# A change to a kernel

A Trainium2 kernel in raw Bass. Each change is traced through the code before it is run; then its result is given, and at the end why.

## The inputs

From the reference program:

~~~python
kernel_name = 'mk_rec_standalone_d1_rec_r8_67ad18'
~~~

The reference program's inputs, by name, type and shape:

~~~text
r_coords: float32 [2048, 10, 2]
r_region_idx: int32 [2048, 10]
r_poi_idx: int32 [2048, 10]
r_car_idx: int32 [2048]
r_week_idx: int32 [2048]
r_time_idx: int32 [2048]
L0_rec_region_tbl: float32 [1250, 8]
L0_rec_poi_tbl: float32 [64, 4]
L0_rec_car_tbl: float32 [62500, 16]
L0_rec_week_tbl: float32 [7, 3]
L0_rec_time_tbl: float32 [1440, 8]
L0_rec_W_rp: float32 [12, 32]
L0_rec_b_rp: float32 [32]
L0_rec_W_co: float32 [2, 8]
L0_rec_b_co: float32 [8]
L0_rec_conv_w: float32 [3, 40, 32]
L0_rec_conv_b: float32 [32]
L0_rec_Wih0: float32 [1024, 59]
L0_rec_Whh0: float32 [1024, 256]
L0_rec_bih0: float32 [1024]
L0_rec_bhh0: float32 [1024]
L0_rec_Wih1: float32 [1024, 256]
L0_rec_Whh1: float32 [1024, 256]
L0_rec_bih1: float32 [1024]
L0_rec_bhh1: float32 [1024]
L0_rec_W1: float32 [256, 512]
L0_rec_b1: float32 [512]
L0_rec_W2: float32 [512, 1024]
L0_rec_b2: float32 [1024]
L0_rec_W3: float32 [1024, 512]
L0_rec_b3: float32 [512]
~~~

## The kernel

This version passes the check below. Parts that the changes do not touch are left out, as marked.

~~~python
from contextlib import ExitStack
import concourse.bass as bass
from concourse import mybir
F32 = mybir.dt.float32
F32R = mybir.dt.float32r
F16 = mybir.dt.float16
BF16 = mybir.dt.bfloat16
I32 = mybir.dt.int32
ALU = mybir.AluOpType
ACT = mybir.ActivationFunctionType
AX = mybir.AxisListType
P = 128
NCOL = 512
# ... lines 14 to 16 left out
DMA = 16
# ... lines 18 to 20 left out
SCALE_FROM = (127 + 14 + 127) * EXP_ONE
UNSCALE_BY = 14 * EXP_ONE
# ... lines 23 to 28 stand in the diff
    def __init__(self, layer, t, counts, bank0, before, slots=None, first=False, last=False, batch=None,
                 x_part=None):
        self.layer, self.t, self.first, self.last = layer, t, first, last
# ... lines 32 to 39 left out
        self.before = before
# ... lines 41 to 51 left out
    def tile(self, t):
        return self.tiles + (8 * t - 2 if t else 0)
# ... lines 54 to 58 left out
def make_cell(base, layer, t, bank0, before, last_t):
    x_part = {(0, 0): 0, (0, 1): 1, (0, 2): 1}.get((layer, t))
    return Cell(layer, t, base.counts(layer, t), bank0, before, first=(t == 0), last=(layer == 1 and t == last_t),
                batch=base.batch, x_part=x_part)
def opening_cells(steps):
    base = Base(0, steps, plain)
    first = make_cell(base, 0, 0, 0, None, steps - 1)
    first.opening = True
# ... lines 67 to 73 stand in the diff
    tiles = 8 * steps - 2
    def cell(base, layer, t, bank0, before):
        return "cell", make_cell(base, layer, t, bank0, before, last_t)
# ... lines 77 to 87 stand in the diff
        yield cell(base, 1, 2, bank, (0, base.tile(4)))
        with eng.Fori(0, steps - 6) as u:
# ... lines 90 to 93 left out
            yield "cell", Cell(0, t, (tile + 8, half + 2, rec + 2, half + 2), bank, (1, tile), slots=(odd, even),
                               batch=n, x_part=2)
            yield "cell", Cell(1, None, (tile, half, rec, rec + 2), bank, (0, tile + 16), slots=(even, odd))
        yield cell(base, 0, last_t - 1, bank, (1, base.tile(last_t - 2)))
# ... lines 98 to 108 left out
        before = (0, base.tiles + tiles)
        if following:
            yield "emb_gates", n + 1, 1
            after = Base(n + 1, steps, reg)
# ... lines 113 to 115 left out
            bank = (bank + 6) % 4
            before = (0, after.tile(1))
            yield "emb_gates", n + 1, 2
            yield cell(base, 1, last_t, bank, before)
            yield cell(after, 0, 1, bank, (1, base.tiles + tiles))
# ... lines 121 to 126 stand in the diff
    yield from body(nbatch - 1, False)
def build(nc, d):
    B, T, _ = d["r_coords"].shape
    REG, D_REG = d["region_tbl"].shape
    POI, D_POI = d["poi_tbl"].shape
    CAR, D_CAR = d["car_tbl"].shape
    WEEK, D_WEEK = d["week_tbl"].shape
# ... lines 134 to 136 left out
    TAPS, D_NV, D_CONV = d["conv_w"].shape
    D_FEAT = D_REG + D_POI + 2
    D_EMB = D_CAR + D_WEEK + D_TIME
    D_X = D_CONV + D_EMB
    GATES, H = d["Whh0"].shape
    HK = H // P
    M = GATES // P
    D1, D2, D3 = d["W1"].shape[1], d["W2"].shape[1], d["W3"].shape[1]
    K1, K2, O = D1 // P, D2 // P, D3 // P
    STEPS = T - TAPS + 1
    NB = B // NCOL
    GR = NCOL // P
# ... lines 149 to 154 left out
    HALF = NCOL // 2
    assert HK == 2 and M == 8 and CH == 2 and D_RP + D_CO == D_NV and D_CONV == Q and D_EMB <= Q
# ... lines 157 to 162 stand in the diff
        def sem(name):
            return ctx.enter_context(nc.semaphore(name))
# ... lines 165 to 169 left out
        coords = sb("coords", [P, NB * GR, T * 2], F32)
        feat = sb("feat", [P, GR, T, D_FEAT], F32)
        emb = sb("emb", [P, GR, 4, Q], F32)
        with ExitStack() as before_chunks:
            poi_all = sb("poi_all", [P, NCOL // SIDES, T], I32, before_chunks)
# ... lines 175 to 181 left out
        emb_tanh = sb("emb_tanh", [P, NCOL], F32)
        emb_in = sb("emb_in", [P, NCOL], F32R)
# ... lines 184 to 188 left out
        b_head = sb("b_head", [P, D3], F32)
# ... lines 190 to 192 left out
        gate_bias = sb("gate_bias", [P, 2, M], F32)
        unscale = sb("unscale", [P, 2, M], F32)
        ident = sb("ident", [P, P], F32)
        before_first = sb("before_first", [P, 1], F32)
        b3_row = sb("b3_row", [P, D3], F32)
        b12 = sb("b12", [P, K2], F32)
# ... lines 199 to 205 stand in the diff
        with ExitStack() as early:
            PAD = (WIN - TAPS) * D_FEAT
            proj_nat = sb("proj_nat", [BIAS_AT + 1, TAPS * D_NV + 1], F32, early)
            proj_t = sb("proj_t", [TAPS * D_NV, PAD + TAPS * D_FEAT + PAD], F32, early)
            proj_bias = sb("proj_bias", [TAPS * D_NV + 1, 1], F32, early)
            conv_w = sb("conv_w", [TAPS * D_NV + 1, TT, D_CONV], F32, early)
# ... lines 212 to 217 stand in the diff
            poi_part = sb("poi_part", [P, 3, D_POI], BF16, early)
            poi_block = sb("poi_block", [P, SIDES, 3, D_POI], BF16, early)
            poi_number = sb("poi_number", [P, 2], F32, early)
            week_tbl = sb("week_tbl", [P, WEEK, D_WEEK], F32, early)
# ... lines 222 to 245 left out
            w12_t = sb("w12_t", [P, K2, H + 1], F32, before_layer1)
        layer_buffers(1)
        with ExitStack() as before_head:
            w3 = sb("w3", [P, K2, D3], F32, before_head)
        h_last = sb("h_last", [P, 2, HK, NCOL], F32R)
        y = sb("y", [P, GR, D3], F32)
        acc = ctx.enter_context(nc.psum_tensor("acc", [P, 4, NCOL], F32))
        aux = ctx.enter_context(nc.psum_tensor("aux", [P, 4, NCOL], F32))
        first_idx_in, small_idx_in, later_idx_in = sem("first_idx_in"), sem("small_idx_in"), sem("later_idx_in")
        coords_in, later_coords_in = sem("coords_in"), sem("later_coords_in")
# ... lines 256 to 267 stand in the diff
        small_zeroed, small_step, small_ready = sem("small_zeroed"), sem("small_step"), sem("small_ready")
# ... lines 269 to 274 left out
        poi_part_step, poi_part_put, poi_block_put = sem("poi_part_step"), sem("poi_part_put"), sem("poi_block_put")
# ... lines 276 to 282 stand in the diff
        wx_acc, wx_hi_put, wx_lo_put = sem("wx_acc"), sem("wx_hi_put"), sem("wx_lo_put")
        emb_copied = sem("emb_copied")
        proj_turned, proj_put = sem("proj_turned"), sem("proj_put")
        band_acc, band_put = sem("band_acc"), sem("band_put")
        conv_bias_acc, conv_bias_put = sem("conv_bias_acc"), sem("conv_bias_put")
        w1_turned, w1_put = sem("w1_turned"), sem("w1_put")
        w12_acc, w12_put = sem("w12_acc"), sem("w12_put")
        head_acc, head_hi_put, head_low_put = sem("head_acc"), sem("head_hi_put"), sem("head_low_put")
# ... lines 291 to 296 stand in the diff
        emb_gates_acc, emb_gates_put = sem("emb_gates_acc"), sem("emb_gates_put")
        conv_acc = sem("conv_acc")
        relu_done, neg_done, tanh_done = sem("relu_done"), sem("neg_done"), sem("tanh_done")
# ... lines 300 to 304 left out
        gate_acc, gate_act = both("gate_acc"), both("gate_act")
# ... lines 306 to 311 left out
        OPENING_TILES = 6
        OWN_STEPS = (WIN, T - WIN)
        tables = {"region": d["region_tbl"], "poi": d["poi_tbl"], "car": d["car_tbl"], "time": d["time_tbl"]}
        EMB_PARTS = [[(j, g, i) for i, g in enumerate((GATE_I, GATE_G, GATE_O))] for j in range(HK)]
        EMB_PARTS.append([(j, GATE_F, 2 * j) for j in range(HK)])
# ... lines 317 to 323 stand in the diff
            return ((n * 3 + HALVES_DMAS) * DMA, (n * 3 * (TT - 1) + PAIR * HALVES_DMAS) * DMA,
# ... lines 325 to 347 left out
        def _(sp):
            def load(out, src, loaded):
                sp.dma_start(out, src, allow_slow_non_contiguous=True).then_inc(loaded, DMA)
# ... lines 351 to 356 left out
            load(w1_nat[:, :, :], d["W1"].rearrange("(a p) n -> p a n", p=P), w1_in)
            w2_rows = d["W2"].rearrange("(k p) n -> p k n", p=P)
# ... lines 359 to 380 stand in the diff
            load(coords[:, GR:NB * GR, :], coord_rows[:, GR:NB * GR, :], later_coords_in)
# ... lines 382 to 405 left out
        def _(pool):
# ... lines 407 to 433 left out
            for n in range(NB):
# ... lines 435 to 444 left out
                def gather_steps(begin, end, poi, landed):
                    for t in range(begin, end):
                        for g in range(GR):
                            gather("region", feat[:, g, t, 0:D_REG], idx["region"][:, n * GR + g, t:t + 1], landed)
                            if poi:
                                gather("poi", feat[:, g, t, D_REG:D_REG + D_POI],
                                       idx["poi"][:, n * GR + g, t:t + 1], landed)
                def copy_coords():
                    nc.gpsimd.tensor_copy(feat[:, :, :, D_REG + D_POI:D_FEAT],
                                          coords[:, n * GR:(n + 1) * GR, :].rearrange("p g (t c) -> p g t c", c=2)
                                          ).then_inc(coords_put, 1)
# ... lines 456 to 461 left out
                def copy_emb():
# ... lines 463 to 467 left out
                    pool.wait_ge(emb_rows_in, (n + 1) * (2 * GR * DMA))
                    nc.gpsimd.tensor_copy(emb[:, :, 1:4, :],
                                          emb[:, :, 0, :].unsqueeze(2).to_broadcast([P, GR, 3, Q])
                                          ).then_inc(emb_copied, 1)
# ... lines 472 to 485 stand in the diff
                        gather_steps(t, t + 1, False, landed)
                        pool.wait_ge(landed, (t - (PAIR_WIN if t < WIN else WIN) + 1) * GR * DMA)
# ... lines 488 to 506 left out
        def _(act):
            def load(out, src, loaded):
                act.dma_start(out, src, allow_slow_non_contiguous=True).then_inc(loaded, DMA)
# ... lines 510 to 521 left out
            load(conv_w[0:TAPS * D_NV, :, :], d["conv_w"].rearrange("k i (s o) -> (k i) s o", s=1)
                 .to_broadcast([TAPS * D_NV, TT, D_CONV]), conv_w_in)
            load(conv_w[TAPS * D_NV:TAPS * D_NV + 1, :, :], d["conv_b"].rearrange("(a s o) -> a s o", a=1, s=1)
# ... lines 525 to 531 stand in the diff
                nc.scalar.copy(proj_t[:, PAD:PAD + TAPS * D_FEAT], aux[0:TAPS * D_NV, 1, 0:TAPS * D_FEAT]
                               ).then_inc(proj_put, 1)
                nc.scalar.copy(proj_bias[:, :], aux[0:TAPS * D_NV + 1, 1, BIAS_AT:BIAS_AT + 1]).then_inc(proj_put, 1)
# ... lines 535 to 539 left out
            def put_w12(m):
                bank = acc[:, (m + 2) % 4, :]
                act.wait_ge(w12_acc, m + 1)
                nc.scalar.copy(w12_t[:, m, :], bank[:, 0:H + 1]).then_inc(w12_put, 1)
            def put_wh_hi(i, begin=0, end=len(QUARTERS)):
                for a in range(begin, end):
                    k, q = QUARTERS[a]
                    act.wait_ge(wh_acc, 4 * i + a + 1)
                    nc.scalar.copy(wh[:, i, HI, k, q * NCOL:(q + 1) * NCOL], aux[:, WH_BANKS[i][a], :]
                                   ).then_inc(wh_hi_put, 1)
# ... lines 550 to 555 left out
            def put_head_hi(a):
                act.wait_ge(head_acc, a + 1)
                nc.scalar.copy(w_head[:, HI, a, :], acc[:, 2 + a, :]).then_inc(head_hi_put, 1)
            def put_turned(out, source, ready, count, put):
                act.wait_ge(ready, count)
                nc.scalar.copy(out, source).then_inc(put, 1)
            def elu_parts(chunk, cols):
                act.wait_ge(conv_acc, chunk + 1)
                if is_first(chunk):
                    act.wait_ge(conv_bias_put, 2)
                else:
                    act.wait_ge(conv_lo_put, chunk)
                nc.scalar.activation(neg_part[:, cols], aux[:, 3, cols], ACT.Relu,
                                     bias=conv_bias_neg[:, 0:1], scale=-1.0).then_inc(neg_done, 1)
                nc.scalar.activation(relu_part[:, cols], aux[:, 3, cols], ACT.Relu,
                                     bias=conv_bias[:, 0:1]).then_inc(relu_done, 1)
# ... lines 572 to 574 left out
            def emb_tanhs(n, source):
                act.wait_ge(emb_turned, n + 1)
# ... lines 577 to 582 stand in the diff
                    nc.scalar.copy(emb_gates[:, g * HK + j, :], aux[:, bank, :]).then_inc(emb_gates_put, 1)
            def cell_acts(s):
                layer = s.layer
                for j in range(HK):
                    if layer == 1:
                        act.wait_ge(h_done[1], ahead + s.half + j - 1)
                    for g in s.gates:
# ... lines 590 to 593 left out
                        else:
                            act.wait_ge(gate_acc[layer], count)
                            source = acc[:, s.bank(j, g), :]
                        m = g * HK + j
                        nc.scalar.activation(gates[layer][:, j, g, :], source,
                                             ACT.Tanh if g == GATE_G else ACT.Sigmoid,
                                             bias=gate_bias[:, layer, m:m + 1],
                                             scale=unscale[:, layer, m:m + 1]).then_inc(gate_act[layer], 1)
# ... lines 602 to 604 left out
            for b in range(2):
# ... lines 606 to 619 stand in the diff
            put_wh_hi(0, 3, 4)
# ... lines 621 to 638 stand in the diff
                    n, c = stage[1:]
# ... lines 640 to 649 left out
        def _(dve):
# ... lines 651 to 655 left out
            nc.vector.memset(one_col[:, :], 1.0).then_inc(one_ready, 1)
# ... lines 657 to 683 left out
            def week_lookup():
                rows = [P, NB * GR, D_WEEK, WEEK]
                dve.wait_ge(small_put, 1)
                dve.wait_ge(week_number_ready, 1)
                nc.vector.tensor_tensor(week_hot[:, :, :], small_idx[:, DAY_AT:DAY_AT + NB * GR].unsqueeze(2)
                                        .to_broadcast([P, NB * GR, WEEK]),
                                        week_number[:, :].unsqueeze(1).to_broadcast([P, NB * GR, WEEK]),
                                        ALU.is_equal).then_inc(week_step, 1)
                dve.wait_ge(week_step, 1)
                dve.wait_ge(week_tbl_in, DMA)
                nc.vector.tensor_tensor(week_part[:, :, :, :], week_hot[:, :, :].unsqueeze(2).to_broadcast(rows),
                                        week_tbl[:, :, :].rearrange("p w d -> p d w").unsqueeze(1).to_broadcast(rows),
                                        ALU.mult).then_inc(week_step, 1)
                dve.wait_ge(week_step, 2)
                nc.vector.tensor_reduce(week_rows[:, :, :], week_part[:, :, :, :], AX.X, ALU.add
                                        ).then_inc(week_put, 1)
            def row_maxima(i):
                dve.wait_ge(w_in[i], DMA)
                nc.vector.tensor_reduce(row_max[:, i, :], w_nat[i][:, :, :], AX.X, ALU.max,
                                        apply_absolute_value=True).then_inc(row_max_done, 1)
# ... lines 704 to 727 left out
            def put_wh_lo(i, begin=0, end=len(QUARTERS)):
                for a in range(begin, end):
                    k, q = QUARTERS[a]
                    cols = slice(q * NCOL, (q + 1) * NCOL)
                    dve.wait_ge(wh_hi_put, 4 * i + a + 1)
                    nc.vector.tensor_tensor(wh[:, i, LO, k, cols], aux[:, WH_BANKS[i][a], :], wh[:, i, HI, k, cols],
                                            ALU.subtract).then_inc(wh_lo_put, 1)
            def put_wx_lo():
                for b in range(4):
                    out, rows = (wx, 3 * Q) if b < 2 else (we, 4 * Q)
                    cols = slice(b % 2 * NCOL, (b % 2 + 1) * NCOL)
                    dve.wait_ge(wx_hi_put, b + 1)
                    nc.vector.tensor_tensor(out[2 * Q:rows, cols], aux[2 * Q:rows, WX_BANKS[b], :],
                                            out[2 * Q:rows, cols].bitcast(F32), ALU.subtract).then_inc(wx_lo_put, 1)
            def put_band():
                dve.wait_ge(band_acc, 1)
                nc.vector.tensor_copy(conv_band[:, :], aux[0:KF, 0, 0:P]).then_inc(band_put, 1)
            def put_conv_bias():
                dve.wait_ge(conv_bias_acc, 1)
                nc.vector.tensor_copy(conv_bias[:, :], aux[:, 1, P:P + 1]).then_inc(conv_bias_put, 1)
# ... lines 748 to 764 stand in the diff
            def put_head_lo(a):
                dve.wait_ge(head_hi_put, a + 1)
# ... lines 767 to 773 stand in the diff
                nc.vector.tensor_scalar(poi_hot[:, 1, :, :], poi_all[:, :, :], float(-POI), poi_number[:, 1:2],
                                        ALU.max, ALU.is_equal).then_inc(poi_step, 1)
                dve.wait_ge(poi_step, 2)
                nc.vector.tensor_tensor(poi_hot[:, 0, :, :], poi_hot[:, 0, :, :], poi_hot[:, 1, :, :], ALU.add
                                        ).then_inc(poi_hot_put, 1)
            def poi_parts():
                dve.wait_ge(poi_tbl_in, SIDES * DMA)
                rest = poi_tbl
                for k in range(3):
                    nc.vector.tensor_copy(poi_part[:, k, :], rest[:, :] if k == 0 else poi_rest[:, k - 1, :]
                                          ).then_inc(poi_part_put, 1)
                    if k < 2:
                        dve.wait_ge(poi_part_put, k + 1)
                        nc.vector.tensor_tensor(poi_rest[:, k, :], rest[:, :] if k == 0 else poi_rest[:, k - 1, :],
                                                poi_part[:, k, :], ALU.subtract).then_inc(poi_part_step, 1)
                        dve.wait_ge(poi_part_step, k + 1)
                dve.wait_ge(block_zeroed, 1)
                dve.wait_ge(poi_part_put, 3)
                for side in range(SIDES):
                    rows = slice(side * POI, (side + 1) * POI)
                    nc.vector.tensor_copy(poi_block[rows, side, :, :], poi_part[rows, :, :]).then_inc(poi_block_put, 1)
            def put_poi():
# ... lines 796 to 803 left out
                for side in range(SIDES):
                    nc.vector.tensor_tensor(feat[:, side * groups:(side + 1) * groups, :, D_REG:D_REG + D_POI],
                                            poi_sum[:, :, side, :].rearrange("p (g t) f -> p g t f", g=groups),
                                            rows[:, :, side, 0, :].rearrange("p (g t) f -> p g t f", g=groups),
                                            ALU.add).then_inc(poi_put, 1)
            def elu(chunk, cols, out, free):
# ... lines 810 to 813 left out
                nc.vector.reciprocal(neg_part[:, cols], neg_part[:, cols]).then_inc(elu_step, 1)
                dve.wait_ge(elu_step, chunk * 4 + 2)
                nc.vector.scalar_tensor_tensor(neg_part[:, cols], tanh_part[:, cols], 2.0, neg_part[:, cols],
                                               ALU.mult, ALU.mult).then_inc(elu_step, 1)
                dve.wait_ge(elu_step, chunk * 4 + 3)
                dve.wait_ge(relu_done, chunk + 1)
# ... lines 820 to 825 left out
                nc.vector.tensor_copy(conv_hi[:, c, to], relu_part[:, cols]).then_inc(conv_hi_put, 1)
                dve.wait_ge(conv_hi_put, chunk + 1)
                nc.vector.tensor_tensor(conv_lo[:, c, to], relu_part[:, cols], conv_hi[:, c, to].bitcast(F32),
# ... lines 829 to 835 stand in the diff
                    nc.vector.tensor_tensor(emb_in[rows, :], emb_tanh[rows, :], emb_in[rows, :].bitcast(F32),
                                            ALU.subtract).then_inc(emb_ready, 1)
            def add_embeddings(s, j, g):
                dve.wait_ge(gate_acc[0], s.tile + s.place(j, g) + 1)
                nc.vector.tensor_tensor(gates[0][:, j, g, :], acc[:, s.bank(j, g), :], emb_gates[:, g * HK + j, :],
                                        ALU.add).then_inc(gate_sum, 1)
            def sums(s, j):
                dve.wait_ge(emb_gates_put, s.batch * M + EMB_BEFORE[j + 1])
                for g in s.gates:
                    add_embeddings(s, j, g)
            def update_c(s, layer, j):
# ... lines 847 to 849 left out
                if layer == 0 and not s.first:
                    if s.opens_f:
                        dve.wait_ge(emb_gates_put, (s.batch + 1) * M)
                    for g in s.gates[0:-1]:
                        add_embeddings(s, j, g)
                dve.wait_ge(gate_act[layer], tile + 2)
# ... lines 856 to 888 left out
            def cell(s):
# ... lines 890 to 906 left out
                else:
# ... lines 908 to 910 left out
                    if not s.leaves:
# ... lines 912 to 954 stand in the diff
                    split_emb(stage[1])
# ... lines 956 to 972 left out
        def _(pe):
            def product_w12(m):
                pe.wait_ge(w2_in[m // 4], DMA)
                if m == 1:
                    pe.wait_ge(small_put, 1)
                if m >= 4:
                    pe.wait_ge(w12_put, m - 3)
                for k in range(K1):
                    mm = nc.tensor.matmul(acc[:, (m + 2) % 4, 0:H + 1], w2[:, k, m * P:(m + 1) * P], w1_t[:, k, :],
                                          start=(k == 0), stop=(k == K1 - 1))
                mm.then_inc(w12_acc, 1)
            def turn_wh(i, free, begin=0):
                layer = 0 if i == 0 else 1
                if begin == 0:
                    pe.wait_ge(w_in[i], DMA)
                    pe.wait_ge(diag_ready[layer], (1, M)[layer])
                for a, ready in enumerate(free, begin):
                    k, q = QUARTERS[a]
                    pe.wait_ge(*ready)
                    for b in range(4):
                        m = 4 * q + b
                        mm = nc.tensor.matmul(aux[:, WH_BANKS[i][a], b * P:(b + 1) * P],
                                              w_nat[i][:, m, k * P:(k + 1) * P], diag[layer][:, m, :],
                                              start=True, stop=True)
                    mm.then_inc(wh_acc, 1)
            def turn_wx(free):
                pe.wait_ge(wx_copied, 3)
                pe.wait_ge(diag_ready[0], 1)
                for b in range(4):
                    first_copy, copies = (0, 3) if b < 2 else (3, 4)
                    pe.wait_ge(*free[b])
                    for i in range(4):
                        m = b % 2 * 4 + i
                        mm = nc.tensor.matmul(aux[0:copies * Q, WX_BANKS[b], i * P:(i + 1) * P],
                                              wx_rep[:, m, first_copy:first_copy + copies, :]
                                              .rearrange("p c k -> p (c k)"), diag[0][:, m, :],
                                              start=True, stop=True)
                    mm.then_inc(wx_acc, 1)
# ... lines 1011 to 1014 left out
            def turn_proj():
                rows, cols = BIAS_AT + 1, TAPS * D_NV + 1
# ... lines 1017 to 1022 stand in the diff
                for s in range(TT):
# ... lines 1024 to 1029 left out
            def poi_rows():
                pe.wait_ge(poi_block_put, SIDES)
# ... lines 1032 to 1037 left out
                                              poi_block[:, :, :, :].rearrange("k s q f -> k (s q f)"),
                                              start=True, stop=True)
# ... lines 1040 to 1046 stand in the diff
                mm.then_inc(head_acc, 1)
# ... lines 1048 to 1055 stand in the diff
                    mm = nc.tensor.transpose(out[0:steps * D_FEAT, g * P:(g + 1) * P],
                                             feat[:, g, begin:begin + steps, :].rearrange("p t f -> p (t f)"),
# ... lines 1058 to 1075 left out
            def cell(s):
# ... lines 1077 to 1082 left out
                for j in range(HK):
                    for g in s.gates:
                        m = g * HK + j
                        rows = slice(m * P, (m + 1) * P)
                        bank = acc[:, s.bank(j, g), :]
                        place = s.place(j, g)
                        opens = place == 0
# ... lines 1090 to 1106 stand in the diff
                        if layer == 0:
                            mm = nc.tensor.matmul(bank, wx[:, rows], x_in[:, s.t, :], start=True,
# ... lines 1109 to 1131 left out
            pe.wait_ge(w1_in, DMA)
            for k in range(K1):
                for a in range(HK):
                    mm = nc.tensor.transpose(acc[:, k // 2, (k % 2 * HK + a) * P:(k % 2 * HK + a + 1) * P],
# ... lines 1136 to 1154 stand in the diff
            pe.wait_ge(first_turned_put, 1)
# ... lines 1156 to 1189 stand in the diff
                    pe.wait_ge(emb_copied, n + 1)
                    turn_emb(aux[:, 2, :])
                elif kind == "emb_gates":
# ... lines 1193 to 1196 left out
                    else:
                        pe.wait_ge(emb_gates_put, n * M + EMB_BEFORE[part])
# ... lines 1199 to 1235 left out
~~~

## The check

Each version is built for the chip and then run in the instruction-level simulator with its race detector on. The run must end, and the outputs must be finite and agree with the reference within bounds. A version can fail by a data race, a semaphore race, a deadlock, NaN or inf, wrong values, a read of memory that it has not written, or a refusal by the build. The simulator fills memory that was never written with NaN and refuses most reads of bytes that still belong to an earlier tile. The race detector takes semaphore waits and drains, with what follows from them, as order. Queue order serves between TensorE's matmuls and transposes, except in the row-tile case below; on another engine it does not order a compute instruction's write after an earlier compute instruction's read, whatever the distance. It also counts as data races, when nothing orders them, two engines on one PSUM bank and 32-partition quadrant, reads included; two matmuls from different row tiles of one tiling mode into one bank and quadrant; and two Pool instructions in which different Q7 cores both read or both write the same 16 partitions, the cores being counted from each operand's start partition. A wait on an engine's compute instruction covers its earlier compute instructions. Most reads of SBUF or PSUM bytes last written under another tensor's name are refused, padding included.

## Change 1, to the kernel above

~~~diff
--- before.py
+++ after.py
@@ -23,6 +23,7 @@
 PAIR = 2
 PAIR_WIN = 4
 SIDES = 2
+POI_PIECES = 4
 CAR_AT, TIME_AT, DAY_AT, SMALL = 0, 32, 64, 96
 BIAS_AT = 64
 class Cell:
@@ -67,7 +68,12 @@
     second = make_cell(base, 0, 1, 6 % 4, (0, base.tile(1)), steps - 1)
     second.x_part = None
     second.follows_opening = True
-    return first, second
+    return (first, second) + early_cells(base, steps - 1)
+def early_cells(base, last_t):
+    bank = 14 % 4
+    return (make_cell(base, 1, 0, bank, (0, base.tile(2)), last_t),
+            make_cell(base, 0, 2, (bank + 6) % 4, (1, base.tile(1)), last_t),
+            make_cell(base, 1, 1, (bank + 6) % 4, (0, base.tile(3)), last_t))
 def stages(eng, nbatch, steps):
     snap = eng.snap
     last_t = steps - 1
@@ -77,11 +83,7 @@
     def body(n, following):
         reg = plain if isinstance(n, int) else snap
         base = Base(n, steps, reg)
-        bank = 14 % 4
-        yield cell(base, 1, 0, bank, (0, base.tile(2)))
-        bank = (bank + 6) % 4
-        yield cell(base, 0, 2, bank, (1, base.tile(1)))
-        yield cell(base, 1, 1, bank, (0, base.tile(3)))
+        bank = (14 + 6) % 4
         yield "turn", n, 1
         yield cell(base, 0, 3, bank, (1, base.tile(2)))
         yield "conv", n, 1
@@ -121,6 +123,9 @@
         else:
             yield cell(base, 1, last_t, bank, (1, base.tile(last_t)))
         yield "head", n
+        if following:
+            for early in early_cells(after, last_t):
+                yield "cell", early
     assert tiles * 2 % 4 == 0 and steps > 6
     with eng.Fori(0, nbatch - 1) as n:
         yield from body(n, True)
@@ -157,6 +162,7 @@
     assert POI & (POI - 1) == 0 and TT == 2 * PAIR and PAIR_WIN == PAIR + TAPS - 1
     assert SIDES * POI == P
     assert K1 == 4 and K2 == 8 and O == 4
+    BIASES = 4 * M + K2
     with ExitStack() as ctx:
         def sb(name, shape, dt, stack=ctx):
             return stack.enter_context(nc.sbuf_tensor(name, shape, dt))
@@ -199,7 +205,6 @@
         head_sum = sb("head_sum", [P, D3], F32)
         one_col = sb("one_col", [P, 1], F32)
         b2_col = sb("b2_col", [P, K2], F32)
-        bias_in = sb("bias_in", [P, 2, 2, M], F32)
         row_max = sb("row_max", [P, 3, M], F32)
         exp_bits = sb("exp_bits", [P, 2, M], I32)
         row_scale = sb("row_scale", [P, 2, M], F32)
@@ -212,6 +217,7 @@
             small_raw = sb("small_raw", [SMALL, P], I32, early)
             small_wrap = sb("small_wrap", [SMALL, P], F32, early)
             small_rows = sb("small_rows", [SMALL, 2], F32, early)
+            bias_nat = sb("bias_nat", [BIASES, P], F32, early)
             poi_sum = sb("poi_sum", [P, GR // SIDES * T, SIDES, D_POI], F32, early)
             poi_tbl = sb("poi_tbl", [P, D_POI], F32, early)
             poi_rest = sb("poi_rest", [P, 2, D_POI], F32, early)
@@ -256,12 +262,12 @@
         poi_all_in, poi_tbl_in = sem("poi_all_in"), sem("poi_tbl_in")
         w_in = [sem(f"w_in{i}") for i in range(3)]
         wx_in = sem("wx_in")
-        bias_loaded = sem("bias_loaded")
+        bias_loaded, bias_turned = sem("bias_loaded"), sem("bias_turned")
         proj_in, conv_w_in = sem("proj_in"), sem("conv_w_in")
         week_tbl_in, b1_in = sem("week_tbl_in"), sem("b1_in")
-        w1_in, w2_in, b2_in, w3_in, b3_in = (sem("w1_in"), [sem("w2_in0"), sem("w2_in1")], sem("b2_in"), sem("w3_in"),
-                                             sem("b3_in"))
-        rows_first_in, rows_in = sem("rows_first_in"), [sem("rows0_in"), sem("rows1_in")]
+        w1_in, w2_in, w3_in, b3_in = sem("w1_in"), [sem("w2_in0"), sem("w2_in1")], sem("w3_in"), sem("b3_in")
+        rows_first_in = [sem("rows_even_in"), sem("rows_odd_in")]
+        rows_in = [sem("rows0_in"), sem("rows1_in")]
         emb_rows_in = sem("emb_rows_in")
         zeroed, proj_zeroed, proj_t_zeroed, block_zeroed = (sem("zeroed"), sem("proj_zeroed"), sem("proj_t_zeroed"),
                                                            sem("block_zeroed"))
@@ -276,7 +282,7 @@
         poi_sum_step, poi_put = sem("poi_sum_step"), sem("poi_put")
         coords_put = sem("coords_put")
         prep, row_max_done = sem("prep"), sem("row_max_done")
-        bias_ready = sem("bias_ready")
+        bias_step, b2_put, bias_ready = sem("bias_step"), sem("b2_put"), sem("bias_ready")
         diag_ready = [sem("diag_ready0"), sem("diag_ready1")]
         wh_acc, wh_hi_put, wh_lo_put = sem("wh_acc"), sem("wh_hi_put"), sem("wh_lo_put")
         wx_copied = sem("wx_copied")
@@ -291,6 +297,7 @@
         b12_ready = sem("b12_ready")
         one_ready, head_sum_step, head_bias_acc, head_bias_put = (sem("one_ready"), sem("head_sum_step"),
                                                                   sem("head_bias_acc"), sem("head_bias_put"))
+        coords_first_put = sem("coords_first_put")
         first_turned, first_turned_put = sem("first_turned"), sem("first_turned_put")
         turned, turned_put = [sem("turned0"), sem("turned1")], [sem("turned0_put"), sem("turned1_put")]
         emb_turned, emb_act, emb_step, emb_ready = sem("emb_turned"), sem("emb_act"), sem("emb_step"), sem("emb_ready")
@@ -317,7 +324,7 @@
         EMB_BEFORE = (0, 3, 6)
         QUARTERS = [(k, q) for k in range(HK) for q in range(2)]
         WX_BANKS = (0, 1, 3, 2)
-        WH_BANKS = ((0, 1, 2, 1), (2, 1, 0, 3), (3, 1, 0, 2))
+        WH_BANKS = ((0, 1, 2, 1), (2, 0, 1, 3), (2, 0, 1, 3))
         acc_read = (gate_sum, gate_act[1])
         HALVES_DMAS = 3 * 2
         def x_count(part, n):
@@ -359,22 +366,20 @@
             for half in range(2):
                 cols = slice(half * (D2 // 2), (half + 1) * (D2 // 2))
                 load(w2[:, :, cols], w2_rows[:, :, cols], w2_in[half])
+            load(w_nat[0][:, :, :], d["Whh0"].rearrange("(m p) k -> p m k", p=P), w_in[0])
             poi_rows_of = d["r_poi_idx"][0:NCOL, :].rearrange("(s b) t -> s (b t)", s=SIDES)
+            piece = NCOL // SIDES * T // POI_PIECES
             for side in range(SIDES):
-                load(poi_all[side * POI:(side + 1) * POI, :, :].rearrange("k b t -> k (b t)"),
-                     poi_rows_of[side:side + 1, :].partition_broadcast(POI)[:, 0, :], poi_all_in)
-            load(w_nat[0][:, :, :], d["Whh0"].rearrange("(m p) k -> p m k", p=P), w_in[0])
+                for i in range(POI_PIECES):
+                    cols = slice(i * piece, (i + 1) * piece)
+                    load(poi_all[side * POI:(side + 1) * POI, :, :].rearrange("k b t -> k (b t)")[:, cols],
+                         poi_rows_of[side:side + 1, cols].partition_broadcast(POI)[:, 0, :], poi_all_in)
             load(wx_nat[:, :, 0:D_X], d["Wih0"].rearrange("(m p) k -> p m k", p=P), wx_in)
             coord_rows = d["r_coords"].rearrange("(g p) t c -> p g (t c)", p=P)
             load(coords[:, 0:GR, :], coord_rows[:, 0:GR, :], coords_in)
-            load(week_tbl[:, :, :].rearrange("p w d -> p (w d)"),
-                 d["week_tbl"].rearrange("(a w) d -> a (w d)", a=1).partition_broadcast(P)[:, 0, :], week_tbl_in)
-            load(w3[:, :, :], d["W3"].rearrange("(k p) n -> p k n", p=P), w3_in)
-            for layer in range(2):
-                for i, k in enumerate(("bih", "bhh")):
-                    load(bias_in[:, layer, i, :], d[f"{k}{layer}"].rearrange("(m p) -> p m", p=P), bias_loaded)
             for i, k in ((1, "Wih1"), (2, "Whh1")):
                 load(w_nat[i][:, :, :], d[k].rearrange("(m p) k -> p m k", p=P), w_in[i])
+            load(w3[:, :, :], d["W3"].rearrange("(k p) n -> p k n", p=P), w3_in)
             load(b3_row[:, :], d["b3"].rearrange("(a n) -> a n", a=1).partition_broadcast(P)[:, 0, :], b3_in)
             load(idx_raw["region"][:, GR:NB * GR, :], rows_of("r_region_idx", GR, NB * GR), later_idx_in)
             load(idx_raw["poi"][:, GR:NB * GR, :], rows_of("r_poi_idx", GR, NB * GR), later_idx_in)
@@ -472,14 +477,13 @@
                 if n == 0:
                     pool.wait_ge(idx_ready, 1)
                     for t in range(PAIR_WIN):
-                        gather_steps(t, t + 1, False, rows_first_in)
-                        pool.wait_ge(rows_first_in, (t + 1) * GR * DMA)
-                    pool.wait_ge(coords_in, DMA)
-                    copy_coords()
+                        if t >= 2:
+                            pool.wait_ge(rows_first_in[t % 2], GR * DMA)
+                        gather_steps(t, t + 1, False, rows_first_in[t % 2])
                     pool.wait_ge(small_put, 1)
                     for g in range(0, GR, 2):
+                        pool.wait_ge(rows_first_in[g // 2], 2 * GR * DMA)
                         gather_emb(g, g + 2)
-                        pool.wait_ge(emb_rows_in, (g + 2) * (2 * DMA))
                     copy_emb()
                     for t in range(PAIR_WIN, T):
                         landed = rows_in[0 if t < WIN else 1]
@@ -525,7 +529,13 @@
                  .to_broadcast([1, TT, D_CONV]), conv_w_in)
             for side in range(SIDES):
                 load(poi_tbl[side * POI:(side + 1) * POI, :], d["poi_tbl"], poi_tbl_in)
-            load(b2_col[:, :], d["b2"].rearrange("(k p) -> p k", p=P), b2_in)
+            load(week_tbl[:, :, :].rearrange("p w d -> p (w d)"),
+                 d["week_tbl"].rearrange("(a w) d -> a (w d)", a=1).partition_broadcast(P)[:, 0, :], week_tbl_in)
+            for layer in range(2):
+                for i, k in enumerate(("bih", "bhh")):
+                    row = (layer * 2 + i) * M
+                    load(bias_nat[row:row + M, :], d[f"{k}{layer}"].rearrange("(m p) -> m p", p=P), bias_loaded)
+            load(bias_nat[4 * M:BIASES, :], d["b2"].rearrange("(k p) -> k p", p=P), bias_loaded)
             def put_proj():
                 act.wait_ge(proj_turned, 1)
                 act.wait_ge(proj_t_zeroed, 1)
@@ -577,6 +587,7 @@
                 if not is_first(n):
                     act.wait_ge(emb_ready, n * 2)
                 nc.scalar.activation(emb_tanh[:, :], source, ACT.Tanh).then_inc(emb_act, 1)
+                nc.scalar.activation(emb_in[:, :], source, ACT.Tanh).then_inc(emb_step, 1)
             def put_emb_gates(n, part):
                 for i, (j, g, bank) in enumerate(EMB_PARTS[part]):
                     act.wait_ge(emb_gates_acc, n * M + EMB_BEFORE[part] + i + 1)
@@ -606,14 +617,19 @@
                 act.wait_ge(w1_turned, b + 1)
                 nc.scalar.copy(w1_t[:, 2 * b:2 * b + 2, 0:H],
                                acc[:, b, :].rearrange("p (k a) -> p k a", k=2)).then_inc(w1_put, 1)
+            for m in range(4):
+                put_w12(m)
             put_proj()
-            for m in range(K2):
+            for m in range(4, K2):
                 put_w12(m)
             act.wait_ge(wx_in, DMA)
             for k, first_col, copies, width in ((0, 0, 3, D_CONV), (3, D_CONV, 4, D_EMB)):
                 nc.scalar.copy(wx_rep[:, :, k:k + copies, 0:width],
                                wx_nat[:, :, first_col:first_col + width].unsqueeze(2)
                                .to_broadcast([P, M, copies, width])).then_inc(wx_copied, 1)
+            act.wait_ge(coords_in, DMA)
+            nc.scalar.copy(feat[:, :, :, D_REG + D_POI:D_FEAT],
+                           coords[:, 0:GR, :].rearrange("p g (t c) -> p g t c", c=2)).then_inc(coords_first_put, 1)
             put_wx_hi()
             put_wh_hi(0, 0, 3)
             put_turned(feat_t[0:KP, 0, :], aux[0:KP, 0, :], first_turned, 1, first_turned_put)
@@ -621,18 +637,19 @@
             elu_parts(0, slice(0, HALF))
             put_head_hi(0)
             diagonal1()
-            put_head_hi(1)
             emb_tanhs(0, acc[:, 0, :])
             put_wh_hi(1)
-            act.wait_ge(bias_ready, 1)
-            first, second = opening_cells(STEPS)
-            cell_acts(first)
+            put_wh_hi(2)
             for part in range(3):
                 put_emb_gates(0, part)
-            put_wh_hi(2)
+            act.wait_ge(bias_ready, 1)
+            first, *others = opening_cells(STEPS)
+            cell_acts(first)
             put_turned(feat_t[0:KP, 1, :], acc[0:KP, 0, :], turned[0], 1, turned_put[0])
+            put_head_hi(1)
             elu_parts(1, slice(0, HALF))
-            cell_acts(second)
+            for s in others:
+                cell_acts(s)
             for stage in stages(act, NB, STEPS):
                 kind = stage[0]
                 if kind == "turn":
@@ -748,17 +765,25 @@
                 dve.wait_ge(conv_bias_put, 1)
                 nc.vector.tensor_scalar(conv_bias_neg[:, :], conv_bias[:, :], -1.0, None, ALU.mult
                                         ).then_inc(conv_bias_put, 1)
+            def add_biases():
+                dve.wait_ge(bias_turned, 1)
+                bias = aux[:, 3, 0:4 * M].rearrange("p (l i m) -> p l i m", l=2, i=2)
+                nc.vector.tensor_copy(gate_bias[:, :, :], bias[:, :, 0, :]).then_inc(bias_step, 1)
+                nc.vector.tensor_copy(b2_col[:, :], aux[:, 3, 4 * M:BIASES]).then_inc(b2_put, 1)
+                dve.wait_ge(bias_step, 1)
+                nc.vector.tensor_tensor(gate_bias[:, :, :], gate_bias[:, :, :], bias[:, :, 1, :], ALU.add
+                                        ).then_inc(bias_ready, 1)
             def add_head_bias():
                 dve.wait_ge(w12_put, K2)
-                dve.wait_ge(b2_in, DMA)
+                dve.wait_ge(b2_put, 1)
                 nc.vector.tensor_tensor(b12[:, :], w12_t[:, :, H], b2_col[:, :], ALU.add).then_inc(b12_ready, 1)
-            def sum_head_bias(begin, end):
-                if begin == 0:
-                    dve.wait_ge(w3_in, DMA)
-                    dve.wait_ge(b12_ready, 1)
-                    nc.vector.tensor_scalar(head_sum[:, :], w3[:, 0, :], b12[:, 0:1], None, ALU.mult
-                                            ).then_inc(head_sum_step, 1)
-                for k in range(max(begin, 1), end):
+            def sum_head_bias():
+                dve.wait_ge(w3_in, DMA)
+                add_head_bias()
+                dve.wait_ge(b12_ready, 1)
+                nc.vector.tensor_scalar(head_sum[:, :], w3[:, 0, :], b12[:, 0:1], None, ALU.mult
+                                        ).then_inc(head_sum_step, 1)
+                for k in range(1, K2):
                     dve.wait_ge(head_sum_step, k)
                     nc.vector.scalar_tensor_tensor(head_sum[:, :], w3[:, k, :], b12[:, k:k + 1], head_sum[:, :],
                                                    ALU.mult, ALU.add).then_inc(head_sum_step, 1)
@@ -767,7 +792,7 @@
                 nc.vector.tensor_tensor(w_head[:, LO, a, :], acc[:, 2 + a, :], w_head[:, HI, a, :].bitcast(F32),
                                         ALU.subtract).then_inc(head_low_put, 1)
             def poi_one_hot():
-                dve.wait_ge(poi_all_in, SIDES * DMA)
+                dve.wait_ge(poi_all_in, SIDES * POI_PIECES * DMA)
                 dve.wait_ge(number_ready, 2 * SIDES)
                 nc.vector.tensor_scalar(poi_hot[:, 0, :, :], poi_all[:, :, :], float(POI - 1), poi_number[:, 0:1],
                                         ALU.min, ALU.is_equal).then_inc(poi_step, 1)
@@ -829,7 +854,6 @@
                                         ALU.subtract).then_inc(conv_lo_put, 1)
             def split_emb(n):
                 dve.wait_ge(emb_act, n + 1)
-                nc.vector.tensor_copy(emb_in[:, :], emb_tanh[:, :]).then_inc(emb_step, 1)
                 dve.wait_ge(emb_step, n + 1)
                 for q in (1, 3):
                     rows = slice(q * Q, (q + 1) * Q)
@@ -912,43 +936,42 @@
                         update_h(s, layer, 1)
             indices(0, "region", REG, slice(0, GR), (first_idx_in, DMA))
             small_indices()
+            week_lookup()
+            poi_parts()
+            add_biases()
+            row_maxima(0)
+            row_scales(0)
+            poi_one_hot()
             put_band()
             put_conv_bias()
-            poi_parts()
-            poi_one_hot()
-            row_maxima(0)
-            row_scales(0)
-            week_lookup()
             put_poi()
             put_wx_lo()
-            add_head_bias()
+            row_maxima(1)
             put_wh_lo(0)
-            dve.wait_ge(bias_loaded, 4 * DMA)
-            nc.vector.tensor_tensor(gate_bias[:, :, :], bias_in[:, :, 0, :], bias_in[:, :, 1, :],
-                                    ALU.add).then_inc(bias_ready, 1)
-            elu(0, slice(0, HALF), (0, slice(0, HALF)), ())
-            sum_head_bias(0, K2 // 2)
-            put_head_lo(0)
-            row_maxima(1)
             row_maxima(2)
             row_scales(1)
-            put_head_lo(1)
+            elu(0, slice(0, HALF), (0, slice(0, HALF)), ())
+            put_head_lo(0)
             split_emb(0)
             put_wh_lo(1)
-            first, second = opening_cells(STEPS)
+            put_wh_lo(2)
+            first, second, third, fourth, fifth = opening_cells(STEPS)
             cell(first)
-            sum_head_bias(K2 // 2, K2)
-            put_wh_lo(2)
+            put_head_lo(1)
             elu(1, slice(0, HALF), (0, slice(HALF, NCOL)), ())
-            dve.wait_ge(head_bias_acc, 1)
-            dve.wait_ge(b3_in, DMA)
-            nc.vector.tensor_tensor(b_head[:, :], acc[:, 1, :], b3_row[:, :], ALU.add).then_inc(head_bias_put, 1)
             cell(second)
             dve.wait_ge(x_second_put, HALVES_DMAS * DMA)
             later = slice(GR, NB * GR)
             indices(1, "region", REG, later, (later_idx_in, 2 * DMA))
+            cell(third)
+            cell(fourth)
+            sum_head_bias()
             dve.wait_ge(idx_ready, 2)
             indices(2, "poi", POI, later, (later_idx_in, 2 * DMA))
+            cell(fifth)
+            dve.wait_ge(head_bias_acc, 1)
+            dve.wait_ge(b3_in, DMA)
+            nc.vector.tensor_tensor(b_head[:, :], aux[:, 0, :], b3_row[:, :], ALU.add).then_inc(head_bias_put, 1)
             for stage in stages(dve, NB, STEPS):
                 kind = stage[0]
                 if kind == "turn_emb":
@@ -1017,6 +1040,10 @@
                 pe.wait_ge(proj_in, (2 * TAPS + 2) * DMA)
                 nc.tensor.transpose(aux[0:cols, 1, 0:rows], proj_nat[:, :], ident[0:rows, 0:rows]
                                     ).then_inc(proj_turned, 1)
+            def turn_biases():
+                pe.wait_ge(bias_loaded, 5 * DMA)
+                nc.tensor.transpose(aux[:, 3, 0:BIASES], bias_nat[:, :], ident[0:BIASES, 0:BIASES]
+                                    ).then_inc(bias_turned, 1)
             def band():
                 pe.wait_ge(proj_put, 2)
                 pe.wait_ge(conv_w_in, 2 * DMA)
@@ -1040,7 +1067,7 @@
                 mm.then_inc(poi_acc, 1)
             def product_head(a):
                 pe.wait_ge(w3_in, DMA)
-                pe.wait_ge(w12_put, K2)
+                pe.wait_ge(w12_put, K2) if a == 0 else pe.wait_ge(gate_act[0], 3 + a)
                 for k in range(K2):
                     mm = nc.tensor.matmul(acc[:, 2 + a, :], w12_t[:, k, a * P:(a + 1) * P], w3[:, k, :],
                                           start=(k == 0), stop=(k == K2 - 1))
@@ -1048,8 +1075,7 @@
             def sum_head_bias():
                 pe.wait_ge(one_ready, 1)
                 pe.wait_ge(head_sum_step, K2)
-                pe.wait_ge(gate_act[0], OPENING_TILES)
-                nc.tensor.matmul(acc[:, 1, :], one_col[:, 0:1].to_broadcast([P, P]), head_sum[:, :], start=True,
+                nc.tensor.matmul(aux[:, 0, :], one_col[:, 0:1].to_broadcast([P, P]), head_sum[:, :], start=True,
                                  stop=True).then_inc(head_bias_acc, 1)
             def turn_steps(out, begin, steps, done):
                 for g in range(GR):
@@ -1090,17 +1116,17 @@
                         if s.opening:
                             if place >= 4:
                                 pe.wait_ge(gate_act[0], place - 3)
-                            elif place >= HK:
-                                pe.wait_ge(head_low_put, place - 1)
+                            elif place == HK:
+                                pe.wait_ge(head_low_put, 1)
                         elif place >= 4:
                             pe.wait_ge(acc_read[layer], s.tile + (place - 3))
                         elif s.follows_opening:
-                            if place < HK:
-                                pe.wait_ge(gate_act[0], place + 3)
+                            if place == 1:
+                                pe.wait_ge(head_low_put, HK)
                             elif place == HK:
                                 pe.wait_ge(turned_put[0], 1)
                             else:
-                                pe.wait_ge(head_bias_put, 1)
+                                pe.wait_ge(gate_act[0], (3, None, None, OPENING_TILES)[place])
                         else:
                             before_layer, before_end = s.before
                             pe.wait_ge(acc_read[before_layer], before_end + (place - 3))
@@ -1136,19 +1162,21 @@
                                              w1_nat[:, a, k * P:(k + 1) * P], ident[:, :])
                 if k % 2 == 1:
                     mm.then_inc(w1_turned, 1)
-            turn_proj()
             pe.wait_ge(w1_put, 2)
             pe.wait_ge(b1_in, DMA)
-            product_w12(0)
-            product_w12(1)
+            for m in range(4):
+                product_w12(m)
+            turn_proj()
+            turn_biases()
+            for m in range(4, K2):
+                product_w12(m)
             band()
-            for m in range(2, K2):
-                product_w12(m)
             poi_rows()
-            turn_wx([(band_put, 1), (conv_bias_put, 1), (conv_bias_put, 1), (poi_put, SIDES)])
+            turn_wx([(band_put, 1), (conv_bias_put, 1), (bias_ready, 1), (poi_put, SIDES)])
             turn_wh(0, [(wx_lo_put, 1), (wx_lo_put, 2), (wx_lo_put, 4)])
-            pe.wait_ge(rows_first_in, GR * PAIR_WIN * DMA)
-            pe.wait_ge(coords_put, 1)
+            for even_odd in range(2):
+                pe.wait_ge(rows_first_in[even_odd], 2 * GR * DMA)
+            pe.wait_ge(coords_first_put, 1)
             pe.wait_ge(wh_lo_put, 1)
             turn_steps(aux[:, 0, :], 0, PAIR_WIN, first_turned)
             turn_wh(0, [(wh_lo_put, 2)], begin=3)
@@ -1156,34 +1184,37 @@
             pe.wait_ge(wx_lo_put, 3)
             conv_pair(0)
             product_head(0)
-            product_head(1)
             pe.wait_ge(emb_copied, 1)
             turn_emb(acc[:, 0, :])
-            turn_wh(1, [(wh_lo_put, 3), (wh_lo_put, 4), (first_turned_put, 1), (relu_done, 1)])
+            turn_wh(1, [(wh_lo_put, 3), (first_turned_put, 1), (wh_lo_put, 4), (relu_done, 1)])
+            turn_wh(2, [(wh_lo_put, 5), (wh_lo_put, 6), (wh_lo_put, 7), (wh_lo_put, 8)])
             pe.wait_ge(emb_ready, 2)
-            first, second = opening_cells(STEPS)
-            cell(first)
-            pe.wait_ge(wh_lo_put, 7)
+            pe.wait_ge(wh_lo_put, 11)
             for part in range(3):
                 if part:
                     pe.wait_ge(emb_gates_put, EMB_BEFORE[part])
                 emb_product(0, part)
-            turn_wh(2, [(wh_lo_put, 8), (emb_gates_put, 5), (emb_gates_put, 7), (emb_gates_put, M)])
+            first, second, *others = opening_cells(STEPS)
+            cell(first)
             pe.wait_ge(rows_in[0], rows_count(0, 0))
             pe.wait_ge(gate_act[0], OPENING_TILES - 1)
             turn_steps(acc[:, 0, :], PAIR, PAIR_WIN, turned[0])
-            sum_head_bias()
+            product_head(1)
             pe.wait_ge(turned_put[0], 1)
-            pe.wait_ge(wh_lo_put, 9)
+            pe.wait_ge(wh_lo_put, 12)
             conv_pair(1)
             cell(second)
-            pe.wait_ge(wh_lo_put, 12)
+            for s in others:
+                cell(s)
+            pe.wait_ge(emb_gates_put, M)
+            sum_head_bias()
             for stage in stages(pe, NB, STEPS):
                 kind = stage[0]
                 if kind == "turn":
                     n, c = stage[1:]
                     pe.wait_ge(rows_in[c], rows_count(n, c))
-                    pe.wait_ge(coords_put, n + 1)
+                    if c == 0:
+                        pe.wait_ge(coords_put, n)
                     turn_steps(aux[:, c, :], c * TT, WIN, turned[c])
                 elif kind == "turn_emb":
                     n = stage[1]
~~~

### Trace

1. Hunks in order.
- `POI_PIECES = 4`; `early_cells` adds (1,0), (0,2), (1,1) to the opening; the loop emits them after "head" instead.
- `bias_in` (128 bytes per partition) leaves; `bias_nat` [40,128] (512 bytes) joins `early`; new semaphores `bias_turned`, `bias_step`, `b2_put`, `coords_first_put`; `rows_first_in` becomes two.
- `WH_BANKS` rows 1 and 2 become (2,0,1,3).
- SP splits POI loads in eight and reorders; biases, b2 and week_tbl move to the ACT queue.
- Pool gathers alternate semaphores; coords for batch 0 are copied by ACT.
- ACT writes `emb_in` itself; the put order changes.
- DVE: `add_biases` from aux bank 3; the b12 sum moves behind `cell(fourth)`; the head bias is read from aux bank 0.
- PE: `turn_biases`, a later `product_head(1)`, opening waits rewritten, `sum_head_bias` into aux bank 0.

2. Opening banks. `first` has six tiles on acc banks 0,1,2,3,0,1. `product_head(0)` writes bank 2 after `w12_put` K2, and place 2 waits `head_low_put` 1. `product_head(1)` writes bank 3 after `gate_act[0]` 4, when tile 3 has been read. `turn_steps(acc[:, 0, :])` follows `gate_act[0]` 5. `second` starts on bank 2: place 0 is covered by value 4 (tile 2 read at 3), place 1 waits `head_low_put` 2, place 2 `turned_put[0]`, place 3 `gate_act[0]` 6. All four banks close with these waits.

3. Loop rotation. The old body used bank 14%4 = 2 for (1,0), then 0 for (0,2) and (1,1). `early_cells` gives 2, 0, 0, and the body continues with (14+6)%4 = 0. The final `body(nbatch - 1, False)` emits no early cells, since the previous trip did. Counts agree.

4. Biases. Five loads give 80; PE waits `5 * DMA`. Row (layer*2+i)*8+m matches `"p (l i m)"`; columns 32..39 are b2. The transpose of [40,128] with `ident[0:40, 0:40]` gives [128,40]. DVE takes one PSUM input in each instruction. `turn_wx` b=2 uses WX_BANKS[2] = 3 and waits `bias_ready` 1, after all three reads of bank 3. This closes.

5. Can the new order deadlock at `add_biases`? DVE needs `bias_turned`; PE reaches it after w12 products 0..3 (banks 2,3,0,1) and `turn_proj`. Product 1 waits `small_put`, which stands in DVE's earlier `small_indices` region. ACT drains products 0..3 before `put_proj`; products 4..7 then wait `w12_put` 1..4. Band waits `proj_put` 2. No cycle is visible.

6. Gathers. Even: t=0 brings 64, waited before t=2, then 128. Odd is the same with t=1,3. A full total is waited each time, so no early completion of another DMA can meet a wait. The removed `emb_rows_in` wait is covered by the total in `copy_emb`. PE waits 128 on both.

7. `emb_in`: ACT writes it after `emb_act`; DVE waits `emb_step` n+1. For n>0 ACT waits `emb_ready` n*2 and has itself waited all `emb_gates_acc` of n-1 and, for the opening cell's reads, `gate_acc[0]`, so PE's reads are over. The source acc bank 0 is overwritten only after `emb_ready` 2. Ordered.

8. wh banks. `turn_wh(1)`: bank 2 after `wh_lo_put` 3, bank 0 after `first_turned_put`, bank 1 after 4, bank 3 after `relu_done` (ACT's neg read is earlier on the same engine). `turn_wh(2)` waits 5,6,7,8 on 2,0,1,3. The embedding products wait 11, freeing 2,0,1; `conv_pair(1)` waits 12. Good.

9. Coords. For batch 0 PE waits `coords_first_put`; for n>=1 Pool's counter gives n, and PE waits `coords_put, n` at c == 0. Consistent.

10. Moved reads of `w12_t`. It is allocated with `w12_t = sb("w12_t", [P, K2, H + 1], F32, before_layer1)`; the next line, dedented, is `layer_buffers(1)`, so the stack has been closed and the layer 1 buffers reuse its bytes. Who still reads `w12_t` late? PE's `product_head(1)` runs after the layer 0 `first` and before the first layer 1 cell: fine.

11. DVE's `add_head_bias` reads `w12_t[:, :, H]`. Formerly it ran right after `put_wx_lo()`, long before any layer 1 cell. Now it stands inside `sum_head_bias()`, after `cell(third)` and `cell(fourth)`. `third` is `make_cell(base, 1, 0, ...)`: ACT writes `gates[1][:, j, g, :]` and DVE writes layer 1 state. Its waits `w12_put` K2 and `b2_put` 1 are long met and hold back nothing.

12. Does the overlay really reach `w12_t`? Its size is 8*257*4 = 8224 bytes. The bodies of `layer_buffers` and the rest of `before_layer1` are left out. But `w3` (16384 bytes), allocated after `layer_buffers(1)`, is loaded by SP with no wait on w12 work and is read together with `w12_t` in `product_head`, so `w3` cannot overlap it. On a stack allocator this puts `w12_t` below `w3`, thus inside what `layer_buffers(1)` takes. `gates[1]` alone, judged by its indexing, is 2*4*512*4 = 16384 bytes. Column H occurs every 1028 bytes across 8 KiB, so at least some of the eight columns would most likely fall on bytes written by `third`. The exact offsets are not visible.

13. Order of that conflict: DVE's own `cell(third)` waits `gate_act[1]`, so ACT's `gates[1]` writes there precede the read by semaphore. It is a deterministic read of bytes last written under another name rather than chiefly a race. Writes of `fifth` could race too, but come later.

14. `w3` itself: `h_last` and `y` reuse it, written only near batch end, while DVE waits `head_bias_acc` before the stages. `sum_head_bias` in aux bank 0 waits `emb_gates_put` M. The shift of `early` overlays cannot be checked from the printed lines.

15. Weighing: banks and counters hold up. The moved `w12_t[:, :, H]` read behind a layer 1 cell is the one fault, met on every schedule if the overlay is as step 12 argues. The forecast is a refused read of another tensor's bytes, with reserve for the unseen offsets.

Verdict before the run: it reads memory that it has not written, or goes out of bounds (chance of passing: 27 in 100).

### Result

The version read memory that it had not written, or went out of bounds.

~~~text
RuntimeError: Attempt to read data for sbuf tensor w12_t (id: 82) accessed memory that's potentially conflicting with
  - tanh_c1 (line 168, 
~~~

## Trying a fix

Step 11 found it: the message's read tensor, `w12_t` (id 82), is the one `add_head_bias` reads after `cell(third)`; the conflicting `tanh_c1` (line 168, then cut) is likely the layer 1 buffer over it. Only that addition must precede layer 1; the eight-step sum may stay.

~~~diff
--- before.py
+++ after.py
@@ -780,5 +780,4 @@
             def sum_head_bias():
                 dve.wait_ge(w3_in, DMA)
-                add_head_bias()
                 dve.wait_ge(b12_ready, 1)
                 nc.vector.tensor_scalar(head_sum[:, :], w3[:, 0, :], b12[:, 0:1], None, ALU.mult
@@ -947,4 +946,5 @@
             put_poi()
             put_wx_lo()
+            add_head_bias()
             row_maxima(1)
             put_wh_lo(0)
~~~

After `put_wx_lo()` the addition precedes every layer 1 write. Its waits are met: ACT issues all `put_w12` before `put_wx_hi`, and `add_biases` stands earlier on DVE. `b12` and `w3` stay readable for the late sum, and no count changes. The remaining risk is a second fault in left-out overlays or in loop waits that the refused read hid; the printed banks and counters hold, so passing is likely. Chance of passing: 83 in 100.

The patched version passed the check.

The run confirms that moving the `b12` addition ahead of every cell ends the refused read, and nothing else fails; the patched version was not run on a chip. It cures the fault: no wait was added, and the eight-step sum stays after `cell(fourth)`. Only the late place of the addition is given up. No other printed read of `w12_t` needs the same mend: `product_head(1)` precedes the layer 1 cells. Change 1's other hunks are not proven singly.

## Why change 1 failed

The deciding rule is the check's: most reads of bytes last written under another tensor's name are refused. It rests on allocation: a buffer taken after a stack block closes may reuse that block's bytes, so the old name is readable only until the new one is written.

Before the change, `add_head_bias()` stood right after `put_wx_lo()`, ahead of every cell. Layer 1 work depends on later DVE results, whose waits cover that earlier read.

On a chip nothing would refuse the read. Where the column H words overlap, `b12` would take activations as bias and the head would be wrong (not run; exact offsets are not printed).

The trace in hindsight. The forecast was right, by the true cause. Steps 10 to 13 decided it. Recounted and correct: 8*257*4 = 8224, 8*512*4 = 16384, stride 1028, 5 loads = 80, `wh_lo_put` 11 and 12.

Step 1 is false in "biases, b2 and week_tbl move to the ACT queue": the `b2_col` load already stood among the ACT loads; its target became `bias_nat`. The gate biases and week_tbl did move.

Step 12's overlay rested on left-out lines and a guess at `gates[1]`; the message settles that there is an overlap and names `tanh_c1`, by its name a layer 1 buffer; it is cut there, so it neither shows nor excludes `gates[1]`. The patched version's run showed no fault in the banks, bias transpose, gathers and coords of steps 2 to 9, nor in the shifted `early` overlays that step 14 left open.

To carry over. When a change moves a helper call later or brings other work forward, check every buffer that the helper reads against the stack block it was allocated in, and find the first write to whatever is allocated after that block closes. Waits on the buffer's producer do not protect a read that now follows its reuse.
